# A change to a kernel

A Trainium2 kernel in raw Bass. Each change is traced through the code before it is run; then its result is given, and at the end why.

## The inputs

From the reference program:

~~~python
kernel_name = 'mk_prb_d1_jaxref_r8_9d3cb8'
~~~

The reference program's inputs, by name, type and shape:

~~~text
L0_attn_x: float32 [2, 512, 256]
L0_attn_w_y: float32 [256, 256]
L0_attn_b_y: float32 [256]
L0_attn_w_x: float32 [256, 256]
L0_attn_b_x: float32 [256]
L0_attn_conv_w: float32 [4, 256]
L0_attn_conv_b: float32 [256]
L0_attn_a_param: float32 [256]
L0_attn_w_ig: float32 [256, 256]
L0_attn_b_ig: float32 [256]
L0_attn_w_ag: float32 [256, 256]
L0_attn_b_ag: float32 [256]
L0_attn_w_out: float32 [256, 256]
L0_attn_b_out: float32 [256]
L0_ffn_w1: float32 [682, 256]
L0_ffn_w3: float32 [682, 256]
L0_ffn_w2: float32 [256, 682]
~~~

## The kernel

This version passes the check below. Parts that the changes do not touch are left out, as marked.

~~~python
from contextlib import ExitStack
import concourse.bass as bass
from concourse import mybir
P = 128
SEQS, SEQ = 2, 512
TOKENS = SEQS * SEQ
D = 256
HIDDEN = 682
TAPS = 4
KC = D // P
TILES = SEQ // P
FULL = HIDDEN // P
TAIL = HIDDEN - FULL * P
HALF = 64
W3_AT = FULL * P + HALF
W13 = W3_AT + HIDDEN
EPS = 1e-5
WARM = 12
WEIGHTS = D * HIDDEN
B_Y, B_X, CONV_B, A_PARAM, B_IG, B_AG, CONV_W = (KC * i for i in range(7))
PARAMS = CONV_W + KC * TAPS
WX, WY, WIG, WAG, WOUT = range(5)
def build(nc: bass.Bass, x, dense, w13t, w2t, params, b_out, out):
# ... lines 24 to 28 left out
    with ctx:
        def sb(name, shape, dt=f32):
            return ctx.enter_context(nc.sbuf_tensor(name, shape, dt))
        def sem(name):
            return ctx.enter_context(nc.semaphore(name))
        x_sb = sb("x_sb", [P, SEQS, TILES, D])
# ... lines 35 to 37 left out
        xt_hi = sb("xt_hi", [P, SEQS, KC, SEQ], f32r)
        xt_lo = sb("xt_lo", [P, SEQS, KC, SEQ], f32r)
        w_raw = sb("w_raw", [P, 5, KC, D])
        w_hi = sb("w_hi", [P, 5, KC, D], f32r)
        w_lo = sb("w_lo", [P, 5, KC, D], f32r)
        w13_raw = sb("w13_raw", [P, KC, W13])
        w13_q = sb("w13_q", [P, KC, W13], f32r)
        below = sb("below", [P, KC, W13], bf16)
        w2_raw = sb("w2_raw", [P, FULL + 1, D])
        w2_q = sb("w2_q", [P, FULL + 1, D], f32r)
        xb = sb("xb", [P, SEQS, KC, TAPS - 1 + SEQ])
        conv = sb("conv", [P, SEQS, KC, SEQ])
        conv_hi = sb("conv_hi", [P, SEQS, KC, SEQ], f32r)
        conv_lo = sb("conv_lo", [P, SEQS, KC, SEQ], f32r)
        tx = sb("tx", [P, SEQS, KC, SEQ])
        ta = sb("ta", [P, SEQS, KC, SEQ])
        g_hi = sb("g_hi", [P, FULL, SEQS, SEQ], f32r)
        g_lo = sb("g_lo", [P, FULL, SEQS, SEQ], f32r)
        gt = sb("gt", [P, SEQS, SEQ], f32r)
        gt_hi = sb("gt_hi", [P, SEQS, SEQ], f32r)
        RING = 3
        par = sb("par", [P, PARAMS])
# ... lines 60 to 66 stand in the diff
        mv = sb("mv", [P, SEQS, TILES, 2])
        ln = sb("ln", [P, 6, SEQS, TILES])
        V, ROOT, R0, SQ, VSQ, RSTD = range(6)
        abs_sum = sb("abs_sum", [P, 4])
        thr = sb("thr", [P, 2, 2])
        scale = sb("scale", [P, 3])
        thr2 = sb("thr2", [P, 2])
        eps = sb("eps", [P, 1])
        quarter = sb("quarter", [P, 1])
        s32 = sb("s32", [P, 1])
        w_flat = w_raw[:, :, :, :].rearrange("p m c n -> p (m c n)")
        silu = w_flat[:, 0:RING * SEQ].rearrange("p (r n) -> p r n", r=RING)
        silu_t = w_flat[:, RING * SEQ:RING * SEQ + TOKENS]
        w13_flat = w13_raw[:, :, :].rearrange("p c n -> p (c n)")
# ... lines 81 to 95 stand in the diff
            return slot[T_SLOT[s]][:, h].rearrange("p (c n) -> p c n", c=KC)
        x_loaded = [sem(f"x_loaded{i}") for i in range(3)]
        w_loaded = [sem(f"w_loaded{m}") for m in range(5)]
# ... lines 99 to 104 stand in the diff
        eps_set = sem("eps_set")
        quarter_set = sem("quarter_set")
        gaps_set = sem("gaps_set")
        stats_set, mv_set, v_set = sem("stats_set"), sem("mv_set"), sem("v_set")
        root_set, r0_set, rstd_step = sem("root_set"), sem("r0_set"), sem("rstd_step")
        xn_set, xt_psum, xt_hi_set, xt_lo_set = sem("xn_set"), sem("xt_psum"), sem("xt_hi_set"), sem("xt_lo_set")
        w_hi_set = sem("w_hi_set")
        w_lo_set = sem("w_lo_set")
        sp_abs, sp_exp, sp_log, rate_set, half_b_set = (
            sem("sp_abs"), sem("sp_exp"), sem("sp_log"), sem("rate_set"), sem("half_b_set"))
        abs13_set, abs2_set, sum13_psum, sum2_psum = (
            sem("abs13_set"), sem("abs2_set"), sem("sum13_psum"), sem("sum2_psum"))
        thr_set, scale2_set, s2_ready = sem("thr_set"), sem("scale2_set"), sem("s2_ready")
        below_set, w13_q_set, w2_q_set = sem("below_set"), sem("w13_q_set"), sem("w2_q_set")
        xb_psum, xb_set = sem("xb_psum"), sem("xb_set")
        tap_set, tap_step, conv_set = sem("tap_set"), sem("tap_step"), sem("conv_set")
        conv_hi_set, conv_lo_set = sem("conv_hi_set"), sem("conv_lo_set")
# ... lines 122 to 136 stand in the diff
        def _(sp):
            def square(m):
                sp.dma_start(w_raw[:, m], dense[m].rearrange("(c p) n -> p c n", p=P)).then_inc(w_loaded[m], 16)
            for i in range(2):
                t = slice(i * TILES // 2, (i + 1) * TILES // 2)
                sp.dma_start(x_sb[:, 0, t], x_dram[0][:, t]).then_inc(x_loaded[i], 16)
# ... lines 143 to 148 stand in the diff
            sp.dma_start(w2_raw[:, 0:FULL], w2t[0:FULL * P].rearrange("(j p) n -> p j n", p=P)).then_inc(w2_loaded, 16)
# ... lines 150 to 159 stand in the diff
                sp.dma_start(out_dram[s][:, t], x_sb[:, s, t]).then_inc(out_stored, 16)
            sp.wait_ge(out_stored, 16 * len(O_ALL))
        @block.gpsimd
        def _(pool):
            nc.gpsimd.memset(ones[:, :], 1.0).then_inc(ones_set, 1)
            nc.gpsimd.memset(ident[:, :], 0.0).then_inc(consts_set, 1)
            nc.gpsimd.memset(w13_raw[:, :, HIDDEN:W3_AT], 0.0).then_inc(gaps_set, 1)
            nc.gpsimd.memset(w2_raw[:, FULL, :], 0.0).then_inc(gaps_set, 1)
            pool.wait_ge(consts_set, 1)
            nc.gpsimd.affine_select(out=ident[:, :], in_=ident[:, :], compare_op=ALU.not_equal, fill=1.0, base=0,
# ... lines 170 to 176 stand in the diff
            def newest_tap(s):
                for c in range(KC):
                    pool.wait_ge(xb_set, KC * s + c + 1)
                    k = TAPS - 1
# ... lines 181 to 191 stand in the diff
                    nc.gpsimd.tensor_tensor(conv_lo[:, s, c], conv[:, s, c], conv_hi[:, s, c].bitcast(f32), ALU.subtract).then_inc(conv_lo_set, 1)
            def lo_of_g(n):
# ... lines 194 to 223 stand in the diff
            def square_hi(m):
                act.wait_ge(w_loaded[m], 16)
                nc.scalar.activation(w_hi[:, m], w_raw[:, m], ACT.Copy).then_inc(w_hi_set, 1)
            def root_of(s):
                act.wait_ge(mv_set, TILES * (s + 1))
                act.wait_ge(eps_set, 1)
                nc.scalar.activation(ln[:, ROOT, s], mv[:, s, :, 1], ACT.Sqrt, bias=eps[:, 0:1]).then_inc(root_set, 1)
            def xt_hi_of(s):
                for h in range(2):
                    act.wait_ge(xt_psum, 2 * s + h + 1)
                    nc.scalar.activation(xt_hi[:, s, :, halves[h]], xt_bank(s, h), ACT.Copy).then_inc(xt_hi_set, 1)
            junk_a = tx[:, :, :, :].rearrange("p s c n -> p (s c n)")
            junk_b = ta[:, :, :, :].rearrange("p s c n -> p (s c n)")
            junk_c = g_hi[:, :, :, :].rearrange("p j s n -> p (j s n)")
            def abs_sum_of(src, chunks, junk, col, done):
                parts, n = src.shape[0], src.shape[-1]
                out = junk[0:parts, 0:chunks * n]
                if chunks > 1:
                    out = out.rearrange("p (c n) -> p c n", c=chunks)
                nc.scalar.activation(out, src, ACT.Abs, accum_out=abs_sum[0:parts, col:col + 1]).then_inc(done, 1)
            act.wait_ge(par_loaded, 16)
            a_par = par[:, A_PARAM:A_PARAM + KC]
# ... lines 246 to 275 stand in the diff
                    nc.scalar.activation(y[:, s, c], slot[Y_SLOT[s]][:, c], ACT.Gelu,
                                         bias=par[:, B_Y + c:B_Y + c + 1]).then_inc(y_set, 1)
            def silu_of(n):
                s, j = HJ[n]
                act.wait_ge(h_psum, n + 1)
                if n >= RING:
                    act.wait_ge(g_set, n - RING + 1)
                nc.scalar.activation(silu[:, n % RING], slot[H_SLOT[s][j]][:, 0], ACT.Silu,
                                     scale=scale[:, 0:1]).then_inc(silu_set, 1)
            def g_hi_of(n):
                s, j = HJ[n]
                act.wait_ge(g_set, n + 1)
                nc.scalar.activation(g_hi[:, j, s], g[:, n % RING], ACT.Copy).then_inc(g_hi_set, 1)
            def conv_hi_of(s):
                for c in range(KC):
                    act.wait_ge(conv_set, KC * s + c + 1)
                    nc.scalar.activation(conv_hi[:, s, c], conv[:, s, c], ACT.Copy).then_inc(conv_hi_set, 1)
            def gate_x(s):
                act.wait_ge(half_b_set, 1)
                act.wait_ge(gx_psum, s + 1)
                for c in range(KC):
                    nc.scalar.activation(tx[:, s, c], slot[GX_SLOT[s]][:, c], ACT.Tanh,
                                         scale=0.5, bias=half_b[:, c:c + 1]).then_inc(tx_set, 1)
            def gate_a(s):
                act.wait_ge(ga_psum, s + 1)
                for c in range(KC):
                    nc.scalar.activation(ta[:, s, c], slot[GA_SLOT[s]][:, c], ACT.Tanh,
                                         scale=0.5, bias=half_b[:, KC + c:KC + c + 1]).then_inc(ta_set, 1)
            def decays(s):
                act.wait_ge(rate_set, 2)
                for c in range(KC):
                    act.wait_ge(ta_set, KC * s + c + 1)
                    nc.scalar.activation(ta[:, s, c], ta[:, s, c], ACT.Exp, scale=a_rate[:, c:c + 1],
                                         bias=a_rate[:, c:c + 1]).then_inc(a_set, 1)
            def mult_of(s):
                act.wait_ge(quarter_set, 1)
                act.wait_ge(a2_set, s + 1)
                for c in range(KC):
                    nc.scalar.activation(xb[:, s, c, TAPS:], xb[:, s, c, TAPS:], ACT.Sqrt, scale=-0.25, bias=quarter[:, 0:1]).then_inc(mult_set, 1)
# ... lines 315 to 365 stand in the diff
            def variance(s):
                for t in range(TILES):
                    dve.wait_ge(stats_set, TILES * s + t + 1)
                    nc.vector.bn_aggr(mv[:, s, t], stats[:, s, t]).then_inc(mv_set, 1)
                dve.wait_ge(mv_set, TILES * (s + 1))
                nc.vector.tensor_scalar(ln[:, V, s], mv[:, s, :, 1], EPS, None, ALU.add).then_inc(v_set, 1)
            def normalise(s):
# ... lines 373 to 382 left out
                nc.vector.scalar_tensor_tensor(out=ln[:, RSTD, s], in0=ln[:, VSQ, s], scalar=1.5, in1=ln[:, R0, s],
                                               op0=ALU.add, op1=ALU.mult).then_inc(rstd_step, 1)
                dve.wait_ge(rstd_step, k + 3)
                for t in range(TILES):
                    nc.vector.tensor_scalar(xn[:, s, t], x_sb[:, s, t], mv[:, s, t, 0:1], ln[:, RSTD, s, t:t + 1],
                                            ALU.subtract, ALU.mult).then_inc(xn_set, 1)
            def xt_lo_of(s):
# ... lines 390 to 428 stand in the diff
                    if i == 1:
                        dve.wait_ge(tap_set, KC * s + c + 1)
                    else:
                        dve.wait_ge(tap_step, KC * (TAPS - 2) * s + KC * (i - 2) + c + 1)
                    nc.vector.scalar_tensor_tensor(
                        out=conv[:, s, c], in0=xb[:, s, c, k:k + SEQ],
                        scalar=par[:, CONV_W + KC * k + c:CONV_W + KC * k + c + 1],
                        in1=conv[:, s, c], op0=ALU.mult, op1=ALU.add).then_inc(conv_set if i == TAPS - 1 else tap_step, 1)
            def first_mult(s):
                dve.wait_ge(conv_set, KC * (s + 1))
                nc.vector.memset(xb[:, s, :, TAPS - 1:TAPS], 0.5).then_inc(mult0_set, 1)
            def ternary_w2():
                dve.wait_ge(s2_ready, 3)
                dve.wait_ge(w13_q_set, 2)
                b2 = below[:, :, :].rearrange("p c n -> p (c n)")[:, 0:(FULL + 1) * D].rearrange("p (j d) -> p j d", d=D)
                nc.vector.tensor_scalar(b2, w2_raw[:, :, :], thr2[:, 1:2], None, ALU.is_lt).then_inc(below_set, 1)
                dve.wait_ge(below_set, 3)
                nc.vector.scalar_tensor_tensor(out=w2_q[:, :, :], in0=w2_raw[:, :, :], scalar=thr2[:, 0:1], in1=b2,
                                               op0=ALU.is_gt, op1=ALU.subtract).then_inc(w2_q_set, 1)
            def g_of(n):
# ... lines 449 to 456 left out
            def gated_input(s):
                dve.wait_ge(tx_set, KC * (s + 1))
                nc.vector.scalar_tensor_tensor(out=tx[:, s], in0=tx[:, s], scalar=1.0, in1=conv[:, s],
                                               op0=ALU.add, op1=ALU.mult).then_inc(nx_step, 1)
            def squares(s):
                dve.wait_ge(a_set, KC * (s + 1))
                nc.vector.tensor_tensor(xb[:, s, :, TAPS:], ta[:, s, :, 1:], ta[:, s, :, 1:], ALU.mult).then_inc(a2_set, 1)
# ... lines 464 to 536 stand in the diff
            def transposes(s):
                for t in range(TILES):
                    pe.wait_ge(xn_set, TILES * s + t + 1)
                    for c in range(KC):
                        mm = nc.tensor.transpose(xt_bank(s, 2 * t // TILES)[:, c, t * P % (SEQ // 2):t * P % (SEQ // 2) + P],
                                                 xn[:, s, t, c * P:(c + 1) * P], ident[:, :])
                    if 2 * (t + 1) % TILES == 0:
                        mm.then_inc(xt_psum, 1)
            def dense_terms(dst, m, terms, first, last, chunk_ready=None):
# ... lines 546 to 553 left out
            def dense_product(dst, m, hi, lo, done, hi_ready=None, lo_ready=None, between=None):
                dense_terms(dst, m, [(w_hi, hi), (w_lo, hi)], True, False, hi_ready)
                if between:
                    between()
                dense_terms(dst, m, [(w_hi, lo)], False, True, lo_ready).then_inc(done, 1)
# ... lines 559 to 566 left out
            def hidden_tail():
                for s in range(SEQS):
                    for c in range(KC):
                        for v in (xt_hi, xt_lo):
                            mm = nc.tensor.matmul(slot[TAIL_SLOT][:, s], w13_q[:, c, FULL * P:(FULL + 1) * P], v[:, s, c],
                                                  start=(c == 0 and v is xt_hi), stop=(c == KC - 1 and v is xt_lo))
                mm.then_inc(t_psum, 1)
            def out_tile(s, i, t):
                at = (t - O_TILES[s][i].start) * D
                return O_BANK[s][i][:, at:at + D]
            def down(s):
                for j in range(FULL + 1):
# ... lines 579 to 585 stand in the diff
                            parts = (g_hi[:, j], g_lo[:, j]) if j < FULL else (gt,)
                            for k, v in enumerate(parts):
                                nc.tensor.matmul(out_tile(s, i, t), v[:, s, rows], w2_q[:, j], start=(j == 0 and t == tiles.start and k == 0),
                                                 stop=False, skip_group_check=True)
            def project(s):
                pe.wait_ge(w_lo_set, WOUT + 1)
# ... lines 592 to 606 left out
                    hi_terms(i)
                    lo_terms(i - 1)
                lo_terms(banks - 1)
            pe.wait_ge(ones_set, 1)
            for _ in range(WARM):
# ... lines 612 to 622 stand in the diff
                    for c in range(KC):
                        for o in range(KC):
                            for w in weights:
                                mm = nc.tensor.matmul(slot[X_SLOT[0]][:, o, halves[h]], w[:, WX, c, o * P:(o + 1) * P],
                                                      part[:, 0, c, halves[h]],
# ... lines 628 to 690 stand in the diff
           L0_ffn_w1, L0_ffn_w3, L0_ffn_w2):
    import numpy as np
    import concourse.bacc as bacc
    from concourse.bass_utils import run_bass_kernel_spmd
    x = np.ascontiguousarray(L0_attn_x)
# ... lines 696 to 712 left out
~~~

## The check

Each version is built for the chip and then run in the instruction-level simulator with its race detector on. The run must end, and the outputs must be finite and agree with the reference within bounds. A version can fail by a data race, a semaphore race, a deadlock, NaN or inf, wrong values, a read of memory that it has not written, or a refusal by the build. The simulator fills memory that was never written with NaN and refuses most reads of bytes that still belong to an earlier tile. The race detector takes semaphore waits and drains, with what follows from them, as order. Queue order serves between TensorE's matmuls and transposes, except in the row-tile case below; on another engine it does not order a compute instruction's write after an earlier compute instruction's read, whatever the distance. It also counts as data races, when nothing orders them, two engines on one PSUM bank and 32-partition quadrant, reads included; two matmuls from different row tiles of one tiling mode into one bank and quadrant; and two Pool instructions in which different Q7 cores both read or both write the same 16 partitions, the cores being counted from each operand's start partition. A wait on an engine's compute instruction covers its earlier compute instructions. Most reads of SBUF or PSUM bytes last written under another tensor's name are refused, padding included.

## Change 1, to the kernel above

~~~diff
--- before.py
+++ after.py
@@ -60,7 +60,8 @@
         half_b = sb("half_b", [P, 2 * KC])
         a_rate = sb("a_rate", [P, KC])
         sp_e = sb("sp_e", [P, 3, KC])
-        b_out_bc = sb("b_out_bc", [P, D])
+        b_row = sb("b_row", [1, D])
+        b_split = sb("b_split", [1, 2, D], f32r)
         ident = sb("ident", [P, P])
         ones = sb("ones", [P, P])
         stats = sb("stats", [P, SEQS, TILES, 6])
@@ -81,15 +82,15 @@
         g = w13_flat[:, 0:RING * SEQ].rearrange("p (r n) -> p r n", r=RING)
         g_t = w13_flat[:, RING * SEQ:RING * SEQ + TOKENS]
         slot = [ctx.enter_context(nc.psum_tensor(f"slot{i}", [P, 2, SEQ], f32)) for i in range(4)]
-        T_SLOT, X_SLOT, Y_SLOT = (0, 1), (2, 0), (3, 1)
-        H_SLOT = ((2, 3, 0, 1, 2), (3, 0, 0, 1, 2))
+        T_SLOT, X_SLOT, Y_SLOT = (0, 1), (2, 0), (3, 2)
+        GX_SLOT, GA_SLOT = (1, 3), (0, 2)
+        H_SLOT = ((1, 0, 2, 1, 0), (2, 1, 0, 2, 1))
         TAIL_SLOT = 3
-        GX_SLOT, GA_SLOT = (1, 3), (2, 0)
         O_TILES = ((range(0, 2), range(2, 4)), (range(0, 2), range(2, 3), range(3, 4)))
-        O_BANK = ((slot[1][:, 0], slot[1][:, 1]), (slot[2][:, 0], slot[2][:, 1], slot[3][:, 0]))
+        O_BANK = ((slot[3][:, 0], slot[3][:, 1]), (slot[0][:, 0], slot[0][:, 1], slot[2][:, 0]))
         O_ALL = [(s, i) for s in range(SEQS) for i in range(len(O_TILES[s]))]
         sums13 = slot[0][:, 0, 0:2]
-        sum2 = slot[2][:, 0, 0:2]
+        sum2 = slot[1][:, 0, 0:2]
         WARM_SLOT = 3
         halves = (slice(0, SEQ // 2), slice(SEQ // 2, SEQ))
         def xt_bank(s, h):
@@ -99,6 +100,8 @@
         w1_loaded, w3_loaded = sem("w1_loaded"), sem("w3_loaded")
         w2_loaded = sem("w2_loaded")
         par_loaded, b_out_loaded = sem("par_loaded"), sem("b_out_loaded")
+        gt_pads_set = sem("gt_pads_set")
+        b_hi_set, b_split_set, b_placed = sem("b_hi_set"), sem("b_split_set"), sem("b_placed")
         out_stored = sem("out_stored")
         ones_set = sem("ones_set")
         consts_set, ident_set, pads_set = sem("consts_set"), sem("ident_set"), sem("pads_set")
@@ -122,15 +125,13 @@
         y_psum, y_set = sem("y_psum"), sem("y_set")
         gx_psum, ga_psum, tx_set, ta_set = sem("gx_psum"), sem("ga_psum"), sem("tx_set"), sem("ta_set")
         a_set, a2_set, mult_set, mult0_set = sem("a_set"), sem("a2_set"), sem("mult_set"), sem("mult0_set")
-        nx_last_set = sem("nx_last_set")
         nx_step, nx_set, h_set, hy_set = sem("nx_step"), sem("nx_set"), sem("h_set"), sem("hy_set")
         hy_hi_set, hy_lo_set = sem("hy_hi_set"), sem("hy_lo_set")
         h_psum, silu_set, g_set, g_hi_set, g_lo_set = (
             sem("h_psum"), sem("silu_set"), sem("g_set"), sem("g_hi_set"), sem("g_lo_set"))
         t_psum, silu_t_set, g_t_set, gt_hi_set, gt_lo_set = (
             sem("t_psum"), sem("silu_t_set"), sem("g_t_set"), sem("gt_hi_set"), sem("gt_lo_set"))
-        x_res_set, o_psum, o_set = sem("x_res_set"), sem("o_psum"), sem("o_set")
-        LAST_HI = 2 * FULL - 2
+        o_psum, o_set = sem("o_psum"), sem("o_set")
         HJ = [(s, j) for s in range(SEQS) for j in range(FULL)]
         block = ctx.enter_context(nc.Block())
         @block.sync
@@ -143,6 +144,8 @@
             square(WX)
             sp.dma_start(x_sb[:, 1], x_dram[1]).then_inc(x_loaded[2], 16)
             square(WY)
+            square(WIG)
+            square(WAG)
             w13_dram = w13t.rearrange("(c p) n -> p c n", p=P)
             sp.dma_start(w13_raw[:, :, 0:HIDDEN], w13_dram[:, :, 0:HIDDEN]).then_inc(w1_loaded, 16)
             sp.dma_start(w13_raw[:, :, W3_AT:W13], w13_dram[:, :, HIDDEN:2 * HIDDEN]).then_inc(w3_loaded, 16)
@@ -150,10 +153,12 @@
             sp.wait_ge(gaps_set, 2)
             sp.dma_start(w2_raw[0:TAIL, FULL], w2t[FULL * P:HIDDEN]).then_inc(w2_loaded, 16)
             sp.dma_start(w2_raw[HALF:HALF + TAIL, FULL], w2t[FULL * P:HIDDEN]).then_inc(w2_loaded, 16)
-            square(WIG)
-            square(WAG)
             square(WOUT)
-            sp.dma_start(b_out_bc[:, :], b_out.partition_broadcast(P)).then_inc(b_out_loaded, 16)
+            sp.dma_start(b_row[:, :], b_out.rearrange("(o d) -> o d", o=1)).then_inc(b_out_loaded, 16)
+            sp.wait_ge(w2_q_set, 1)
+            sp.wait_ge(b_split_set, 1)
+            for k in range(2):
+                sp.dma_start(w2_q[TAIL + k:TAIL + k + 1, FULL].bitcast(f32), b_split[:, k].bitcast(f32)).then_inc(b_placed, 16)
             for n, (s, i) in enumerate(O_ALL):
                 sp.wait_ge(o_set, n + 1)
                 t = slice(O_TILES[s][i].start, O_TILES[s][i].stop)
@@ -170,7 +175,6 @@
                                     pattern=[[-1, P]], channel_multiplier=1).then_inc(ident_set, 1)
             nc.gpsimd.memset(abs_sum[:, 3:4], 0.0).then_inc(consts_set, 1)
             nc.gpsimd.memset(xb[:, :, :, 0:TAPS - 1], 0.0).then_inc(pads_set, 1)
-            nc.gpsimd.memset(gt[:, :, :].bitcast(f32), 0.0).then_inc(pads_set, 1)
             def square_lo(m):
                 pool.wait_ge(w_hi_set, m + 1)
                 nc.gpsimd.tensor_tensor(w_lo[:, m], w_raw[:, m], w_hi[:, m].bitcast(f32), ALU.subtract).then_inc(w_lo_set, 1)
@@ -181,11 +185,6 @@
                     nc.gpsimd.tensor_scalar(conv[:, s, c], xb[:, s, c, k:k + SEQ],
                                             par[:, CONV_W + KC * k + c:CONV_W + KC * k + c + 1],
                                             par[:, CONV_B + c:CONV_B + c + 1], ALU.mult, ALU.add).then_inc(tap_set, 1)
-            def residual(s):
-                pool.wait_ge(xn_set, TILES * (s + 1))
-                pool.wait_ge(b_out_loaded, 16)
-                for t in range(TILES):
-                    nc.gpsimd.tensor_tensor(x_sb[:, s, t], x_sb[:, s, t], b_out_bc[:, :], ALU.add).then_inc(x_res_set, 1)
             def lo_of_conv(s):
                 for c in range(KC):
                     pool.wait_ge(conv_hi_set, KC * s + c + 1)
@@ -194,30 +193,27 @@
                 s, j = HJ[n]
                 pool.wait_ge(g_hi_set, n + 1)
                 nc.gpsimd.tensor_tensor(g_lo[:, j, s], g[:, n % RING], g_hi[:, j, s].bitcast(f32), ALU.subtract).then_inc(g_lo_set, 1)
+            def lo_of_hy(s):
+                for c in range(KC):
+                    pool.wait_ge(hy_hi_set, KC * s + c + 1)
+                    nc.gpsimd.tensor_tensor(conv_lo[:, s, c], tx[:, s, c], conv_hi[:, s, c].bitcast(f32), ALU.subtract).then_inc(hy_lo_set, 1)
+            pool.wait_ge(xn_set, TILES)
             square_lo(WX)
             square_lo(WY)
+            square_lo(WIG)
             pool.wait_ge(par_loaded, 16)
             newest_tap(0)
+            square_lo(WAG)
             newest_tap(1)
-            square_lo(WIG)
-            square_lo(WAG)
             lo_of_conv(0)
+            lo_of_conv(1)
             square_lo(WOUT)
-            for n in range(6):
+            pool.wait_ge(b_hi_set, 1)
+            nc.gpsimd.tensor_tensor(b_split[:, 1], b_row[:, :], b_split[:, 0].bitcast(f32), ALU.subtract).then_inc(b_split_set, 1)
+            for n in range(2 * FULL):
                 lo_of_g(n)
-            lo_of_conv(1)
-            for n in range(6, 2 * FULL):
-                lo_of_g(n)
-            residual(0)
-            residual(1)
             for s in range(SEQS):
-                pool.wait_ge(mult0_set, s + 1)
-                pool.wait_ge(nx_step, s + 1)
-                pool.wait_ge(mult_set, KC * (s + 1))
-                nc.gpsimd.tensor_tensor(tx[:, s, 1], tx[:, s, 1], xb[:, s, 1, TAPS - 1:], ALU.mult).then_inc(nx_last_set, 1)
-            for c in range(KC):
-                pool.wait_ge(hy_hi_set, c + 1)
-                nc.gpsimd.tensor_tensor(conv_lo[:, 0, c], tx[:, 0, c], conv_hi[:, 0, c].bitcast(f32), ALU.subtract).then_inc(hy_lo_set, 1)
+                lo_of_hy(s)
         @block.scalar
         def _(act):
             act.dma_start(par[:, :], params).then_inc(par_loaded, 16)
@@ -246,30 +242,14 @@
             nc.scalar.activation(sp_e[:, 0], a_par, ACT.Abs).then_inc(sp_abs, 1)
             act.wait_ge(sp_abs, 1)
             nc.scalar.activation(sp_e[:, 1], sp_e[:, 0], ACT.Exp, scale=-1.0).then_inc(sp_exp, 1)
-            root_of(0)
-            square_hi(WX)
-            square_hi(WY)
-            xt_hi_of(0)
-            root_of(1)
-            act.wait_ge(w1_loaded, 16)
-            abs_sum_of(w13_raw[:, :, 0:HIDDEN], KC, junk_a, 0, abs13_set)
-            act.wait_ge(w3_loaded, 16)
-            abs_sum_of(w13_raw[:, :, W3_AT:W13], KC, junk_b, 1, abs13_set)
             act.wait_ge(sp_exp, 1)
             nc.scalar.activation(sp_e[:, 2], sp_e[:, 1], ACT.Ln, bias=1.0).then_inc(sp_log, 1)
-            xt_hi_of(1)
             def xb_of(s):
                 act.wait_ge(pads_set, 1)
                 act.wait_ge(xb_psum, s + 1)
                 for c in range(KC):
                     nc.scalar.activation(xb[:, s, c, TAPS - 1:], slot[X_SLOT[s]][:, c], ACT.Identity,
                                          bias=par[:, B_X + c:B_X + c + 1]).then_inc(xb_set, 1)
-            xb_of(0)
-            act.wait_ge(w2_loaded, 48)
-            act.wait_ge(consts_set, 2)
-            abs_sum_of(w2_raw[:, 0:FULL, :], FULL, junk_c, 2, abs2_set)
-            abs_sum_of(w2_raw[0:TAIL, FULL, :], 1, junk_c[:, FULL * D:], 3, abs2_set)
-            xb_of(1)
             def gelu_of(s):
                 act.wait_ge(y_psum, s + 1)
                 for c in range(KC):
@@ -315,51 +295,74 @@
             def hy_hi_of(s, c):
                 act.wait_ge(hy_set, KC * s + c + 1)
                 nc.scalar.activation(conv_hi[:, s, c], tx[:, s, c], ACT.Copy).then_inc(hy_hi_set, 1)
+            root_of(0)
+            square_hi(WX)
+            xt_hi_of(0)
+            square_hi(WY)
+            root_of(1)
             square_hi(WIG)
+            xb_of(0)
+            xt_hi_of(1)
+            act.wait_ge(w1_loaded, 16)
+            abs_sum_of(w13_raw[:, :, 0:HIDDEN], KC, junk_a, 0, abs13_set)
+            square_hi(WAG)
+            xb_of(1)
+            conv_hi_of(0)
+            act.wait_ge(w3_loaded, 16)
+            abs_sum_of(w13_raw[:, :, W3_AT:W13], KC, junk_b, 1, abs13_set)
             gelu_of(0)
+            conv_hi_of(1)
             gelu_of(1)
-            square_hi(WAG)
+            gate_x(0)
+            act.wait_ge(w2_loaded, 48)
+            act.wait_ge(consts_set, 2)
+            abs_sum_of(w2_raw[:, 0:FULL, :], FULL, junk_c, 2, abs2_set)
+            abs_sum_of(w2_raw[0:TAIL, FULL, :], 1, junk_c[:, FULL * D:], 3, abs2_set)
+            gate_a(0)
+            square_hi(WOUT)
+            act.wait_ge(b_out_loaded, 16)
+            nc.scalar.activation(b_split[:, 0], b_row[:, :], ACT.Copy).then_inc(b_hi_set, 1)
+            gate_x(1)
+            gate_a(1)
             act.wait_ge(w_lo_set, WIG + 1)
             silu_of(0)
             silu_of(1)
-            conv_hi_of(0)
+            g_hi_of(0)
+            act.wait_ge(t_psum, 1)
+            act.wait_ge(w_lo_set, WOUT + 1)
+            nc.scalar.activation(silu_t[HALF:HALF + TAIL], slot[TAIL_SLOT][0:TAIL].rearrange("p s n -> p (s n)"), ACT.Silu,
+                                 scale=scale[0:TAIL, 0:1]).then_inc(silu_t_set, 1)
+            g_hi_of(1)
             silu_of(2)
-            g_hi_of(0)
-            square_hi(WOUT)
-            g_hi_of(1)
             silu_of(3)
             g_hi_of(2)
             silu_of(4)
             g_hi_of(3)
+            g_hi_of(4)
+            decays(0)
+            decays(1)
+            mult_of(0)
+            mult_of(1)
             silu_of(5)
-            g_hi_of(4)
             silu_of(6)
             g_hi_of(5)
-            conv_hi_of(1)
-            gate_x(0)
+            hy_hi_of(0, 0)
+            hy_hi_of(0, 1)
+            silu_of(7)
             g_hi_of(6)
-            gate_a(0)
-            act.wait_ge(t_psum, 1)
-            act.wait_ge(w_lo_set, WOUT + 1)
-            nc.scalar.activation(silu_t[HALF:HALF + TAIL], slot[TAIL_SLOT][0:TAIL].rearrange("p s n -> p (s n)"), ACT.Silu,
-                                 scale=scale[0:TAIL, 0:1]).then_inc(silu_t_set, 1)
-            silu_of(7)
             silu_of(8)
             g_hi_of(7)
             silu_of(9)
-            decays(0)
-            gate_x(1)
-            gate_a(1)
-            decays(1)
-            mult_of(0)
-            mult_of(1)
-            for s in range(SEQS):
-                for c in range(KC):
-                    hy_hi_of(s, c)
+            g_hi_of(8)
+            g_hi_of(9)
+            hy_hi_of(1, 0)
+            hy_hi_of(1, 1)
         @block.vector
         def _(dve):
             nc.vector.memset(eps[:, :], EPS).then_inc(eps_set, 1)
             nc.vector.memset(quarter[:, :], 0.25).then_inc(quarter_set, 1)
+            nc.vector.memset(gt[32:HALF].bitcast(f32), 1.0).then_inc(gt_pads_set, 1)
+            nc.vector.memset(gt[96:P].bitcast(f32), 0.0).then_inc(gt_pads_set, 1)
             def statistics(s, tiles):
                 for t in tiles:
                     nc.vector.bn_stats(stats[:, s, t], x_sb[:, s, t]).then_inc(stats_set, 1)
@@ -390,39 +393,29 @@
                 for h in range(2):
                     dve.wait_ge(xt_hi_set, 2 * s + h + 1)
                     nc.vector.tensor_tensor(xt_lo[:, s, :, halves[h]], xt_bank(s, h), xt_hi[:, s, :, halves[h]].bitcast(f32), ALU.subtract).then_inc(xt_lo_set, 1)
-            for i in range(2):
-                dve.wait_ge(x_loaded[i], 16)
-                statistics(0, range(i * TILES // 2, (i + 1) * TILES // 2))
-            variance(0)
-            normalise(0)
-            dve.wait_ge(x_loaded[2], 16)
-            statistics(1, range(TILES))
-            variance(1)
-            normalise(1)
-            xt_lo_of(0)
-            dve.wait_ge(par_loaded, 16)
-            nc.vector.tensor_scalar(half_b[:, :], par[:, B_IG:B_IG + 2 * KC], 0.5, None, ALU.mult).then_inc(half_b_set, 1)
-            dve.wait_ge(sum13_psum, 1)
-            nc.vector.tensor_scalar(thr[:, 0], sums13, 0.5 / WEIGHTS, None, ALU.mult).then_inc(thr_set, 1)
-            nc.vector.tensor_scalar(thr[:, 1], sums13, -0.5 / WEIGHTS, None, ALU.mult).then_inc(thr_set, 1)
-            nc.vector.tensor_scalar(scale[:, 0:2], sums13, 1.0 / WEIGHTS, None, ALU.mult).then_inc(thr_set, 1)
-            dve.wait_ge(thr_set, 2)
-            dve.wait_ge(gaps_set, 1)
-            parts = (slice(0, W3_AT), slice(W3_AT, W13))
-            for i, cols in enumerate(parts):
-                nc.vector.tensor_scalar(below[:, :, cols], w13_raw[:, :, cols], thr[:, 1, i:i + 1], None, ALU.is_lt).then_inc(below_set, 1)
-            xt_lo_of(1)
-            for i, cols in enumerate(parts):
-                dve.wait_ge(below_set, i + 1)
-                nc.vector.scalar_tensor_tensor(out=w13_q[:, :, cols], in0=w13_raw[:, :, cols], scalar=thr[:, 0, i:i + 1],
-                                               in1=below[:, :, cols], op0=ALU.is_gt, op1=ALU.subtract).then_inc(w13_q_set, 1)
-            dve.wait_ge(sum2_psum, 1)
-            nc.vector.tensor_scalar(scale[:, 2:3], sum2[:, 0:1], sum2[:, 1:2], 1.0 / WEIGHTS, ALU.add, ALU.mult).then_inc(s2_ready, 1)
-            nc.vector.tensor_scalar(thr2[:, 0:1], sum2[:, 0:1], sum2[:, 1:2], 0.5 / WEIGHTS, ALU.add, ALU.mult).then_inc(s2_ready, 1)
-            nc.vector.tensor_scalar(thr2[:, 1:2], sum2[:, 0:1], sum2[:, 1:2], -0.5 / WEIGHTS, ALU.add, ALU.mult).then_inc(s2_ready, 1)
-            dve.wait_ge(s2_ready, 1)
-            dve.wait_ge(thr_set, 3)
-            nc.vector.tensor_tensor(s32[:, :], scale[:, 1:2], scale[:, 2:3], ALU.mult).then_inc(scale2_set, 1)
+            def threshold_13():
+                dve.wait_ge(sum13_psum, 1)
+                nc.vector.tensor_scalar(thr[:, 0], sums13, 0.5 / WEIGHTS, None, ALU.mult).then_inc(thr_set, 1)
+                nc.vector.tensor_scalar(thr[:, 1], sums13, -0.5 / WEIGHTS, None, ALU.mult).then_inc(thr_set, 1)
+                nc.vector.tensor_scalar(scale[:, 0:2], sums13, 1.0 / WEIGHTS, None, ALU.mult).then_inc(thr_set, 1)
+            def ternary_13():
+                dve.wait_ge(thr_set, 2)
+                dve.wait_ge(gaps_set, 1)
+                parts = (slice(0, W3_AT), slice(W3_AT, W13))
+                for i, cols in enumerate(parts):
+                    nc.vector.tensor_scalar(below[:, :, cols], w13_raw[:, :, cols], thr[:, 1, i:i + 1], None, ALU.is_lt).then_inc(below_set, 1)
+                for i, cols in enumerate(parts):
+                    dve.wait_ge(below_set, i + 1)
+                    nc.vector.scalar_tensor_tensor(out=w13_q[:, :, cols], in0=w13_raw[:, :, cols], scalar=thr[:, 0, i:i + 1],
+                                                   in1=below[:, :, cols], op0=ALU.is_gt, op1=ALU.subtract).then_inc(w13_q_set, 1)
+            def threshold_2():
+                dve.wait_ge(sum2_psum, 1)
+                nc.vector.tensor_scalar(scale[:, 2:3], sum2[:, 0:1], sum2[:, 1:2], 1.0 / WEIGHTS, ALU.add, ALU.mult).then_inc(s2_ready, 1)
+                nc.vector.tensor_scalar(thr2[:, 0:1], sum2[:, 0:1], sum2[:, 1:2], 0.5 / WEIGHTS, ALU.add, ALU.mult).then_inc(s2_ready, 1)
+                nc.vector.tensor_scalar(thr2[:, 1:2], sum2[:, 0:1], sum2[:, 1:2], -0.5 / WEIGHTS, ALU.add, ALU.mult).then_inc(s2_ready, 1)
+                dve.wait_ge(s2_ready, 1)
+                dve.wait_ge(thr_set, 3)
+                nc.vector.tensor_tensor(s32[:, :], scale[:, 1:2], scale[:, 2:3], ALU.mult).then_inc(scale2_set, 1)
             def older_tap(s, i):
                 k = TAPS - 1 - i
                 for c in range(KC):
@@ -464,73 +457,82 @@
             def recurrence(s):
                 dve.wait_ge(mult0_set, s + 1)
                 dve.wait_ge(nx_step, s + 1)
-                dve.wait_ge(mult_set, KC * s + 1)
-                nc.vector.tensor_tensor(tx[:, s, 0], tx[:, s, 0], xb[:, s, 0, TAPS - 1:], ALU.mult).then_inc(nx_set, 1)
-                dve.wait_ge(y_set, KC * (s + 1))
-                for c in range(KC):
-                    dve.wait_ge((nx_set, nx_last_set)[c], s + 1)
+                dve.wait_ge(mult_set, KC * (s + 1))
+                nc.vector.tensor_tensor(tx[:, s], tx[:, s], xb[:, s, :, TAPS - 1:], ALU.mult).then_inc(nx_set, 1)
+                dve.wait_ge(nx_set, s + 1)
+                for c in range(KC):
                     nc.vector.tensor_tensor_scan(tx[:, s, c], ta[:, s, c], tx[:, s, c], 0.0, ALU.mult, ALU.add).then_inc(h_set, 1)
-                    dve.wait_ge(h_set, KC * s + c + 1)
-                    nc.vector.tensor_tensor(tx[:, s, c], tx[:, s, c], y[:, s, c], ALU.mult).then_inc(hy_set, 1)
-            def lo_of_second_hy(c):
-                dve.wait_ge(hy_lo_set, KC)
-                dve.wait_ge(hy_hi_set, KC + c + 1)
-                nc.vector.tensor_tensor(conv_lo[:, 1, c], tx[:, 1, c], conv_hi[:, 1, c].bitcast(f32), ALU.subtract).then_inc(hy_lo_set, 1)
+            def gated_output(s, c):
+                dve.wait_ge(y_set, KC * s + c + 1)
+                dve.wait_ge(h_set, KC * s + c + 1)
+                nc.vector.tensor_tensor(tx[:, s, c], tx[:, s, c], y[:, s, c], ALU.mult).then_inc(hy_set, 1)
             def output(n):
                 s, i = O_ALL[n]
                 dve.wait_ge(o_psum, n + 1)
-                dve.wait_ge(x_res_set, TILES * (s + 1))
                 t = slice(O_TILES[s][i].start, O_TILES[s][i].stop)
                 nc.vector.tensor_tensor(x_sb[:, s, t], O_BANK[s][i][:, 0:len(O_TILES[s][i]) * D].rearrange("p (t d) -> p t d", d=D),
                                         x_sb[:, s, t], ALU.add).then_inc(o_set, 1)
+            for i in range(2):
+                dve.wait_ge(x_loaded[i], 16)
+                statistics(0, range(i * TILES // 2, (i + 1) * TILES // 2))
+            variance(0)
+            normalise(0)
+            dve.wait_ge(x_loaded[2], 16)
+            statistics(1, range(TILES))
+            variance(1)
+            xt_lo_of(0)
+            normalise(1)
+            dve.wait_ge(par_loaded, 16)
+            nc.vector.tensor_scalar(half_b[:, :], par[:, B_IG:B_IG + 2 * KC], 0.5, None, ALU.mult).then_inc(half_b_set, 1)
+            older_tap(0, 1)
+            xt_lo_of(1)
+            older_tap(0, 2)
+            older_tap(0, 3)
+            first_mult(0)
+            older_tap(1, 1)
+            older_tap(1, 2)
+            threshold_13()
+            older_tap(1, 3)
+            first_mult(1)
+            ternary_13()
+            gated_input(0)
+            threshold_2()
+            ternary_w2()
             dve.wait_ge(sp_log, 1)
             nc.vector.scalar_tensor_tensor(out=sp_e[:, 1], in0=par[:, A_PARAM:A_PARAM + KC], scalar=0.0, in1=sp_e[:, 2],
                                            op0=ALU.max, op1=ALU.add).then_inc(rate_set, 1)
             dve.wait_ge(rate_set, 1)
             nc.vector.tensor_scalar(a_rate[:, :], sp_e[:, 1], -4.0, None, ALU.mult).then_inc(rate_set, 1)
-            older_tap(0, 1)
-            older_tap(0, 2)
-            older_tap(0, 3)
-            first_mult(0)
             g_of(0)
             g_of(1)
-            older_tap(1, 1)
-            g_of(2)
-            older_tap(1, 2)
-            g_of(3)
-            older_tap(1, 3)
-            first_mult(1)
-            g_of(4)
-            g_of(5)
-            ternary_w2()
-            g_of(6)
-            gated_input(0)
+            gated_input(1)
             dve.wait_ge(silu_t_set, 1)
             nc.vector.scalar_tensor_tensor(out=g_t[HALF:HALF + TAIL], in0=silu_t[HALF:HALF + TAIL], scalar=s32[HALF:HALF + TAIL, 0:1],
                                            in1=slot[TAIL_SLOT][HALF:HALF + TAIL].rearrange("p s n -> p (s n)"), op0=ALU.mult, op1=ALU.mult).then_inc(g_t_set, 1)
-            g_of(7)
-            g_of(8)
-            g_of(9)
-            dve.wait_ge(g_hi_set, LAST_HI)
-            for n in range(LAST_HI, 2 * FULL):
-                dve.wait_ge(g_set, n + 1)
-                nc.vector.tensor_copy(g_hi[:, HJ[n][1], HJ[n][0]], g[:, n % RING]).then_inc(g_hi_set, 1)
+            g_of(2)
             dve.wait_ge(g_t_set, 1)
-            dve.wait_ge(pads_set, 2)
+            dve.wait_ge(gt_pads_set, 2)
             nc.vector.tensor_copy(gt_hi[HALF:HALF + TAIL].rearrange("p s n -> p (s n)"), g_t[HALF:HALF + TAIL]).then_inc(gt_hi_set, 1)
-            squares(0)
             nc.vector.tensor_copy(gt[0:TAIL].rearrange("p s n -> p (s n)"), g_t[HALF:HALF + TAIL]).then_inc(gt_hi_set, 1)
+            g_of(3)
             dve.wait_ge(gt_hi_set, 1)
             nc.vector.tensor_tensor(gt[HALF:HALF + TAIL].rearrange("p s n -> p (s n)"), g_t[HALF:HALF + TAIL],
                                     gt_hi[HALF:HALF + TAIL].rearrange("p s n -> p (s n)").bitcast(f32), ALU.subtract).then_inc(gt_lo_set, 1)
-            gated_input(1)
+            g_of(4)
+            squares(0)
             squares(1)
             recurrence(0)
+            g_of(5)
+            gated_output(0, 0)
+            gated_output(0, 1)
+            g_of(6)
             recurrence(1)
-            lo_of_second_hy(0)
-            output(0)
-            lo_of_second_hy(1)
-            for n in range(1, len(O_ALL)):
+            g_of(7)
+            gated_output(1, 0)
+            gated_output(1, 1)
+            g_of(8)
+            g_of(9)
+            for n in range(len(O_ALL)):
                 output(n)
         @block.tensor
         def _(pe):
@@ -579,7 +581,9 @@
                     if j < FULL:
                         pe.wait_ge(g_lo_set, FULL * s + j + 1)
                     else:
+                        pe.wait_ge(gt_hi_set, 2)
                         pe.wait_ge(gt_lo_set, 1)
+                        pe.wait_ge(b_placed, 32)
                     for i, tiles in enumerate(O_TILES[s]):
                         for t in tiles:
                             rows = slice(t * P, (t + 1) * P)
@@ -612,11 +616,14 @@
                 nc.tensor.matmul(slot[WARM_SLOT][:, 0, 0:P], ones[:, :], ones[:, :], start=True, stop=True)
             pe.wait_ge(ident_set, 1)
             transposes(0)
+            def sums_of_w13():
+                pe.wait_ge(abs13_set, 2)
+                pe.wait_ge(xb_set, 2 * KC)
+                nc.tensor.matmul(sums13, ones[:, :], abs_sum[:, 0:2], start=True, stop=True).then_inc(sum13_psum, 1)
             def sum_of_w2():
                 pe.wait_ge(abs2_set, 2)
-                pe.wait_ge(xb_set, KC)
+                pe.wait_ge(tx_set, KC)
                 nc.tensor.matmul(sum2, ones[:, :], abs_sum[:, 2:4], start=True, stop=True).then_inc(sum2_psum, 1)
-            pe.wait_ge(w_lo_set, WX + 1)
             def first_x_terms(weights, part, ready):
                 for h in range(2):
                     pe.wait_ge(ready, h + 1)
@@ -628,63 +635,63 @@
                                                       start=(part is xt_hi and h == 0 and c == 0 and w is w_hi),
                                                       stop=(part is xt_lo and c == KC - 1), skip_group_check=True)
                 return mm
-            first_x_terms((w_hi, w_lo), xt_hi, xt_hi_set)
+            pe.wait_ge(w_hi_set, WX + 1)
+            first_x_terms((w_hi,), xt_hi, xt_hi_set)
+            pe.wait_ge(w_lo_set, WX + 1)
+            first_x_terms((w_lo,), xt_hi, xt_hi_set)
+            first_x_terms((w_hi,), xt_lo, xt_lo_set).then_inc(xb_psum, 1)
+            pe.wait_ge(w_hi_set, WY + 1)
+            dense_terms(slot[Y_SLOT[0]], WY, [(w_hi, xt_hi[:, 0])], True, False)
+            transposes(1)
             pe.wait_ge(w_lo_set, WY + 1)
-            dense_terms(slot[Y_SLOT[0]], WY, [(w_hi, xt_hi[:, 0]), (w_lo, xt_hi[:, 0])], True, False)
-            transposes(1)
-            pe.wait_ge(abs13_set, 2)
-            pe.wait_ge(xt_lo_set, 1)
-            nc.tensor.matmul(sums13, ones[:, :], abs_sum[:, 0:2], start=True, stop=True).then_inc(sum13_psum, 1)
-            first_x_terms((w_hi,), xt_lo, xt_lo_set).then_inc(xb_psum, 1)
-            dense_terms(slot[Y_SLOT[0]], WY, [(w_hi, xt_lo[:, 0])], False, True).then_inc(y_psum, 1)
-            pe.wait_ge(thr_set, 3)
+            dense_terms(slot[Y_SLOT[0]], WY, [(w_lo, xt_hi[:, 0])], False, False)
             pe.wait_ge(xt_hi_set, 4)
             dense_terms(slot[X_SLOT[1]], WX, [(w_hi, xt_hi[:, 1]), (w_lo, xt_hi[:, 1])], True, False)
             pe.wait_ge(xt_lo_set, 4)
             dense_terms(slot[X_SLOT[1]], WX, [(w_hi, xt_lo[:, 1])], False, True).then_inc(xb_psum, 1)
-            dense_product(slot[Y_SLOT[1]], WY, xt_hi[:, 1], xt_lo[:, 1], y_psum, between=sum_of_w2)
+            dense_terms(slot[Y_SLOT[0]], WY, [(w_hi, xt_lo[:, 0])], False, True).then_inc(y_psum, 1)
+            pe.wait_ge(xb_set, KC)
+            dense_product(slot[Y_SLOT[1]], WY, xt_hi[:, 1], xt_lo[:, 1], y_psum)
+            def gate_product(s, m, slots, done, between=None):
+                pe.wait_ge(w_lo_set, m + 1)
+                dense_product(slot[slots[s]], m, conv_hi[:, s], conv_lo[:, s], done,
+                              (conv_hi_set, KC * s + 1), (conv_lo_set, KC * s + 1), between)
+            gate_product(0, WIG, GX_SLOT, gx_psum, sums_of_w13)
+            pe.wait_ge(thr_set, 3)
+            gate_product(0, WAG, GA_SLOT, ga_psum)
+            pe.wait_ge(y_set, KC)
+            gate_product(1, WIG, GX_SLOT, gx_psum, sum_of_w2)
+            pe.wait_ge(y_set, 2 * KC)
+            gate_product(1, WAG, GA_SLOT, ga_psum)
             pe.wait_ge(w13_q_set, 2)
             pe.wait_ge(s2_ready, 3)
             hidden(0)
-            pe.wait_ge(y_set, KC)
+            pe.wait_ge(ta_set, KC)
             hidden(1)
-            pe.wait_ge(xb_set, 2 * KC)
+            pe.wait_ge(tx_set, 2 * KC)
+            hidden_tail()
+            pe.wait_ge(ta_set, 2 * KC)
             hidden(2)
-            pe.wait_ge(y_set, 2 * KC)
+            pe.wait_ge(g_set, 1)
             hidden(3)
-            pe.wait_ge(g_set, 1)
+            pe.wait_ge(g_set, 2)
             hidden(4)
-            pe.wait_ge(g_set, 2)
+            pe.wait_ge(w2_q_set, 1)
+            pe.wait_ge(g_t_set, 1)
+            down(0)
+            pe.wait_ge(g_set, 3)
             hidden(5)
-            pe.wait_ge(g_set, 3)
+            pe.wait_ge(g_set, 4)
             hidden(6)
-            def gate_product(s, m, slots, done):
-                pe.wait_ge(w_lo_set, m + 1)
-                dense_product(slot[slots[s]], m, conv_hi[:, s], conv_lo[:, s], done,
-                              (conv_hi_set, KC * s + 1), (conv_lo_set, KC * s + 1))
-            pe.wait_ge(g_set, 4)
-            gate_product(0, WIG, GX_SLOT, gx_psum)
             pe.wait_ge(g_set, 5)
-            gate_product(0, WAG, GA_SLOT, ga_psum)
+            hidden(7)
             pe.wait_ge(g_set, 6)
-            hidden_tail()
+            hidden(8)
             pe.wait_ge(g_set, 7)
-            hidden(7)
-            pe.wait_ge(tx_set, KC)
-            hidden(8)
-            pe.wait_ge(ta_set, KC)
             hidden(9)
-            pe.wait_ge(g_t_set, 1)
-            gate_product(1, WIG, GX_SLOT, gx_psum)
-            pe.wait_ge(g_set, 8)
-            gate_product(1, WAG, GA_SLOT, ga_psum)
-            pe.wait_ge(w2_q_set, 1)
+            project(0)
             pe.wait_ge(g_set, 9)
-            down(0)
-            pe.wait_ge(g_set, 10)
-            pe.wait_ge(tx_set, 2 * KC)
             down(1)
-            project(0)
             project(1)
 def kernel(L0_attn_x, L0_attn_w_y, L0_attn_b_y, L0_attn_w_x, L0_attn_b_x, L0_attn_conv_w, L0_attn_conv_b,
            L0_attn_a_param, L0_attn_w_ig, L0_attn_b_ig, L0_attn_w_ag, L0_attn_b_ag, L0_attn_w_out, L0_attn_b_out,
~~~

### Trace

1. Hunks in order.
 - Buffers: `b_out_bc` goes. `b_row [1,256]` and `b_split [1,2,256]` f32r arrive.
 - PSUM map: Y becomes (3,2), GX stays (1,3), GA becomes (0,2), H becomes ((1,0,2,1,0),(2,1,0,2,1)). Outputs use slot 3, then slot 0 and slot 2 bank 0. `sum2` moves to slot 1.
 - Semaphores: `gt_pads_set`, `b_hi_set`, `b_split_set`, `b_placed` arrive. `nx_last_set`, `x_res_set`, `LAST_HI` go.
 - SP: gate weights load earlier, and two row DMAs write `w2_q`.
 - Pool: the `gt` memset, `residual` and half of the recurrence product go. All `hy` low parts come in.
 - ACT, DVE, PE: reordered. The last two `g_hi` return to ACT, and `gt` pads are set on DVE.

2. Is the bias added once per token? TAIL = 682 - 640 = 42, so the DMAs fill `w2_q` rows 42 and 43 of chunk 5 with high and low parts. `gt[32:HALF]` is set to 1.0. Then `gt[0:TAIL]` overwrites rows 0..41 after `dve.wait_ge(gt_pads_set, 2)`, so rows 42..63 stay 1.0. Rows 44..63 of `w2_raw` are the memset zeros and quantise to 0. Rows 64..105 get the low part of `g_t`; rows 106..127 hold 0.0 against zero weights. The product adds hi + lo exactly once, matching the removed residual add.

3. Are these bytes ordered? SP waits `w2_q_set` 1, after the DVE write, and `b_split_set` 1. The Pool subtraction behind that waits `b_hi_set`, whose ACT copy waits `b_out_loaded` 16. Both halves are covered. PE waits `b_placed` 32, the full total of two DMAs, and `gt_hi_set` 2 plus `gt_lo_set` 1. No partial count is used. The DMA views are f32 on both sides, so the SP queue makes no cast, which the Trainium skill reserves for GpSimd. Memset starts 32 and 96 each span one quadrant.

4. PSUM, first half. Slot 0 holds transposes(0). `first_x_terms` over `xt_lo` waits `xt_lo_set` 1 and 2, after both readers, so X1 may enter slot 0. X0 is in slot 2 and Y0 in slot 3, after the warm matmuls of the same engine. Y1 enters slot 2 after `xb_set` 2. GX0 enters slot 1 after `xt_hi_set` 4 and `xt_lo_set` 4. `sums13` enters slot 0 bank 0 after `xb_set` 4; GA0 follows `thr_set` 3. GX1 enters slot 3 after `y_set` 2; GA1 enters slot 2 after `y_set` 4. `sum2` enters slot 1 after `tx_set` 2. The Trainium skill says a first matmul clears the whole bank's bits; neither sum shares a bank with an open group.

5. PSUM, second half. hidden(0), slot 1: `s2_ready` 3. hidden(1), slot 0: `ta_set` 2. Tail, slot 3: `tx_set` 4. hidden(2), slot 2: `ta_set` 4. hidden(3), slot 1: `g_set` 1. hidden(4), slot 0: `g_set` 2. down(0), slot 3: `g_t_set` 1 follows both tail readers. hidden(5) to hidden(9) use slots 2,1,0,2,1, whose previous users are n = 2,3,4,5,6, and wait `g_set` 3,4,5,6,7. down(1) needs slots 0 and 2, last used by n = 7 and 8; `g_set` 9 covers both. No conflict.

6. Split start flags in X0: the first call has only `w_hi`, so `h == 0 and c == 0` starts banks o = 0 and 1. Columns 256..511 then meet clear bits and overwrite. The `w_lo` call never starts. Y0's three calls carry (True, False), (False, False), (False, True). These sums are complete.

7. Deadlock, early. DVE stops at `threshold_13` for `sum13_psum`. PE needs `conv_hi_set` 2, `xb_set` 4 and `abs13_set` 2. ACT reaches these before `conv_hi_of(1)`, which needs the later `older_tap(1, 3)`. DVE has finished conv(0) and for its taps needs Pool's `newest_tap(1)`, which needs `xb_of(1)`. `sum2` needs `tx_set` 2, and `gate_x(0)` needs GX0, which needs Pool's `lo_of_conv(0)`. Pool gets there with `w_hi_set` 4 and `xb_set` 4. ACT's gate_a(0) needs GA0 only, so `square_hi(WOUT)` follows.

8. Deadlock, late. `down(0)` needs g 0..4, all produced before `squares(0)`. ACT issues `g_hi_of(4)`, both decays, then waits `a2_set`; DVE issues both squares before recurrence(0), which needs `mult_set` 2. `silu_of(5)` follows mult_of(1), and g_of(5) needs it only after recurrence(0). hidden(9) needs g_of(6). ACT's `g_hi_of(7)` needs g_of(7), after recurrence(1) with `mult_set` 4. g_of(8) finds silu 8 already issued, and silu 9 precedes g_of(9). Pool's lo_of_g(9) needs no PE work behind project(0). The queues progress. The ring waits inside `g_of` are in omitted lines.

9. Reused SBUF. `junk_a` and `junk_b` alias `tx` and `ta`; gate_x(0) waits `gx_psum`, behind the `abs13_set` 2 wait. `junk_c` aliases `g_hi`, behind `sum2_psum`. `silu` covers WX..WIG and waits `w_lo_set` 3; `silu_t` covers floats 1536..2559, WAG and WOUT, and waits 5. `hy_hi_of` rewrites `conv_hi` only after `ta_set` of its sequence, behind the gate matmuls. `squares` rewrites `xb` after `first_mult` has waited `conv_set`. `y` is declared in omitted lines.

10. Removed waits. `x_res_set` guarded the residual, now gone; output writes `x_sb` after `o_psum`, behind PE's `xn_set` waits and so after the normalising reads. `nx_set` now covers both chunks, and recurrence waits `mult_set` 2 or 4. `hy_set` rises in the order that `hy_hi_of` expects. `pads_set` 1 is now the only pad increment.

11. Space grows by 3072 - 1024 = 2048 bytes per partition. Three declaration lines are omitted, so the total cannot be formed.

12. Weighing: the riskiest new access is PE's read of the DMA-placed rows 42 and 43, closed by `pe.wait_ge(b_placed, 32)`. Remaining doubt is space and the builder's view of f32 bits written into an f32r operand; the f32 memset of `gt` has that form already. The forecast is a pass.

Verdict before the run: it passes the check (chance of passing: 77 in 100).

### Result

The version passed the check. It also gave the right result on a Trainium2 chip.

## Why change 1 passed

A near version failed with a data race:

~~~text
RaceCondition: Serialization hazard (Pool instruction with Q7 core 2 writing SBUF partitions 32-47 then Pool instruction with Q7 core 0 writing SBUF partitions 32-47): the earlier instruction is Pool instruction #12 and engine Pool is only synchronized with Pool instructions through #6 when the current instruction issues; two Q7 cores both reading, or both writing, the same 16 SBUF partitions at the same time can corrupt data and hang the Pool engine (seen on trn2 hardware). Make the Pool engine wait for the earlier instruction's completion before it issues the current one.
Earlier instruction:
[cut]
~~~

From that version to this one:

~~~diff
--- before.py
+++ after.py
@@ -101,4 +101,5 @@
         w2_loaded = sem("w2_loaded")
         par_loaded, b_out_loaded = sem("par_loaded"), sem("b_out_loaded")
+        gt_pads_set = sem("gt_pads_set")
         b_hi_set, b_split_set, b_placed = sem("b_hi_set"), sem("b_split_set"), sem("b_placed")
         out_stored = sem("out_stored")
@@ -175,6 +176,4 @@
             nc.gpsimd.memset(abs_sum[:, 3:4], 0.0).then_inc(consts_set, 1)
             nc.gpsimd.memset(xb[:, :, :, 0:TAPS - 1], 0.0).then_inc(pads_set, 1)
-            nc.gpsimd.memset(gt[32:HALF].bitcast(f32), 1.0).then_inc(pads_set, 1)
-            nc.gpsimd.memset(gt[96:P].bitcast(f32), 0.0).then_inc(pads_set, 1)
             def square_lo(m):
                 pool.wait_ge(w_hi_set, m + 1)
@@ -363,4 +362,6 @@
             nc.vector.memset(eps[:, :], EPS).then_inc(eps_set, 1)
             nc.vector.memset(quarter[:, :], 0.25).then_inc(quarter_set, 1)
+            nc.vector.memset(gt[32:HALF].bitcast(f32), 1.0).then_inc(gt_pads_set, 1)
+            nc.vector.memset(gt[96:P].bitcast(f32), 0.0).then_inc(gt_pads_set, 1)
             def statistics(s, tiles):
                 for t in tiles:
@@ -511,5 +512,5 @@
             g_of(2)
             dve.wait_ge(g_t_set, 1)
-            dve.wait_ge(pads_set, 3)
+            dve.wait_ge(gt_pads_set, 2)
             nc.vector.tensor_copy(gt_hi[HALF:HALF + TAIL].rearrange("p s n -> p (s n)"), g_t[HALF:HALF + TAIL]).then_inc(gt_hi_set, 1)
             nc.vector.tensor_copy(gt[0:TAIL].rearrange("p s n -> p (s n)"), g_t[HALF:HALF + TAIL]).then_inc(gt_hi_set, 1)
~~~

The easiest place to break was the pad fill of `gt`. The bias rows need ones in partitions 42 and 43, so the fill became two partial memsets that start at 32 and 96.

In the near version Pool issued `nc.gpsimd.memset(gt[32:HALF].bitcast(f32), 1.0)` directly after full-height memsets, with no wait between. By the rule in the check, cores are counted from the operand's start partition. Core 0 therefore writes 32-47 in that memset, while core 2 writes 32-47 in an operand that starts at 0. The message reports exactly this crossing and gives the rule. The later instruction is the `gt[32:HALF]` memset, the only Pool operand in the printed lines that starts at 32. The message names the earlier one only as #12, which is likely the `xb` pad memset or another start-0 write just before.

Here both memsets are `nc.vector.memset`, so no Q7 core touches `gt`. Every printed Pool operand now starts at partition 0, `b_split[:, 1]` included, so cores keep their own partitions. `dve.wait_ge(gt_pads_set, 2)` orders both fills before the writes of `gt[0:TAIL]` and of `gt[HALF:HALF + TAIL]`, which overlap them. PE reads `gt` after `gt_hi_set` 2 and `gt_lo_set` 1, which follow that wait. The placed weight rows are held by `pe.wait_ge(b_placed, 32)`.

The trace in hindsight. Steps 2 to 5 carried the forecast: pad values, the bias placement and the PSUM handovers recount correctly. The place that broke the near version was missed. Step 3 checked the memset starts only against quadrants, and no step tested Pool operands for Q7 cores crossing partitions. Step 12 ranked `b_placed` as the riskiest access instead.

Step 10 is false as worded: "`pads_set` 1 is now the only pad increment". `gt_pads_set` also receives two, from DVE.

The result settles both doubts of step 12, the space total and the f32 write into `w2_q`. Steps 8, 9 and 11 leaned on omitted lines, for the ring waits in `g_of`, for `y` and for three declarations.

To carry over. When a change adds or moves a Pool instruction whose operand starts above partition 0, count the Q7 cores from that start. Look for a completion wait between it and earlier Pool instructions that touch the same 16 partitions from another start.
